# A change to a kernel

A Trainium2 kernel in raw Bass. Each change is traced through the code before it is run; then its result is given, and at the end why.

## The inputs

The reference program's inputs, by name, type and shape:

~~~text
x: float32 [8, 56, 256]
ctx_2048: float32 [8, 1500, 256]
mask_Bx1xSxS2_ff0: float32 [8, 1, 56, 1500]
mask_BxS2_bf1: bool [8, 1500]
mask_BxS2_ik0: int32 [8, 1500]
L0_xattn_Wq: float32 [256, 256]
L0_xattn_bq: float32 [256]
L0_xattn_Wk: float32 [256, 64]
L0_xattn_bk: float32 [64]
L0_xattn_Wv: float32 [256, 64]
L0_xattn_bv: float32 [64]
L0_xattn_Wo: float32 [256, 256]
L0_xattn_bo: float32 [256]
L0_xattn_gamma: float32 [256]
L0_xattn_beta: float32 [256]
L1_xattn_Wq: float32 [256, 256]
L1_xattn_Wk: float32 [256, 256]
L1_xattn_Wv: float32 [256, 256]
L1_xattn_Wo: float32 [256, 256]
L1_xattn_ln_gamma: float32 [256]
L1_xattn_ln_beta: float32 [256]
L1_xattn_gate: float32 [1]
L2_xattn_q_w: float32 [256, 256]
L2_xattn_q_b: float32 [256]
L2_xattn_kv_w: float32 [256, 512]
L2_xattn_kv_b: float32 [512]
L2_xattn_out_w: float32 [256, 256]
L2_xattn_out_b: float32 [256]
L2_xattn_postnorm_w: float32 [256]
L2_xattn_mlp_w1: float32 [256, 1024]
L2_xattn_mlp_b1: float32 [1024]
L2_xattn_mlp_w2: float32 [1024, 256]
L2_xattn_mlp_b2: float32 [256]
L3_xattn_ln1_w: float32 [256]
L3_xattn_ln1_b: float32 [256]
L3_xattn_q_w: float32 [256, 256]
L3_xattn_q_b: float32 [256]
L3_xattn_k_w: float32 [256, 256]
L3_xattn_k_b: float32 [256]
L3_xattn_v_w: float32 [256, 256]
L3_xattn_v_b: float32 [256]
L3_xattn_cproj_w: float32 [256, 256]
L3_xattn_cproj_b: float32 [256]
L3_xattn_ln2_w: float32 [256]
L3_xattn_ln2_b: float32 [256]
L3_xattn_fc_w: float32 [256, 1024]
L3_xattn_fc_b: float32 [1024]
L3_xattn_proj_w: float32 [1024, 256]
L3_xattn_proj_b: float32 [256]
~~~

## The kernel

This version passes the check below. Parts that the changes do not touch are left out, as marked.

~~~python
from contextlib import ExitStack
import concourse.bass as bass
from concourse import mybir
F32 = mybir.dt.float32
F32R = mybir.dt.float32r
BF16 = mybir.dt.bfloat16
U8 = mybir.dt.uint8
I32 = mybir.dt.int32
ALU = mybir.AluOpType
ACT = mybir.ActivationFunctionType
AX = mybir.AxisListType
NB = 8
LQ = 56
LK = 1500
D = 256
KT = D // 128
NT = -(-LK // 128)
LKP = NT * 128
LAST = LK - (NT - 1) * 128
PAIR = 2 * LQ
GW = 8 * LQ
NEG = -float(2.0 ** 100)
GELU_C = 0.044715
GELU_S = 0.7978845608028654
HEADS = (32, 16, 16, 16)
GROUPS = (4, 2, 2, 2)
SCALE = (8 ** -0.5, 0.25, 1.0 / 16, 0.25)
KEYS = (LK, LK, LK + LQ, LK)
KV = (64, 256, 256, 256)
KOFF = (0, 128, 640, 1152)
KVCOLS = 1664
VP = {}
for _name, _n in (("bk0", 1), ("bk2", 2), ("bk3", 2), ("bq0", 4), ("bq2", 2), ("bq3", 2), ("g1", 2), ("b1", 2),
                  ("pw", 2), ("ln1w", 2), ("ln1b", 2), ("ln2w", 2), ("ln2b", 2), ("mb2", 8), ("mb3", 8),
                  ("hm", 8), ("hm0", 8), ("e56", LQ), ("ident", 128)):
    VP[_name] = (sum(n for _, n in VP.values()), _n)
VPW = sum(n for _, n in VP.values())
RP = {n: i for i, n in enumerate(("bv0", "bo0", "g0", "be0", "bv2", "ob2", "b22", "bv3", "cb3", "b23", "bv1"))}
RPN = 10
def units(layer):
    if layer != 2:
        return ((0, 500), (500, 500), (1000, 500))
    return ((0, 390), (390, 390), (780, 388), (1168, 388))
def key_tiles(layer):
    t = [(128 * i, 128) for i in range(NT - 1)] + [(128 * (NT - 1), LAST)]
    return t + [(LK, LQ)] if layer == 2 else t
BEFORE_MAX = (6, 3, 3, 3)
KCHUNKS = ((0, 512), (512, 512), (1024, LK - 1024))
def project_uses():
    def chunk(c):
        return [("at", c, 0), ("at", c, 1), ("k", 1, 0, c), ("k", 1, 1, c), ("v", 1, 2 * c), ("v", 1, 2 * c + 1)]
    keys = lambda l: [("k", l, g, c) for c in range(3) for g in range(2)]
    values = lambda l: [("v", l, j) for j in range(NT // 2)]
    ahead = [("ct", j) for j in range(NT // 2)] + [("k", 0, 0, c) for c in range(3)] + [("v0", j) for j in range(2)]
    return {"c0": chunk(1) + chunk(2), "c1": keys(2), "s2": values(2), "c2": keys(3), "s3": values(3),
            "ahead": ahead, "chunk0": chunk(0)}
CHAIN = {
    "post0": ["ot", "norm_a", "norm_b", "ont", "o"],
    "post1": ["ot", "norm", "ont", "o"],
    "post2": ["ot", "norm", "ont", "o"],
    "post3": ["ot", "norm", "ont", "o"],
    "mlp": ["yt", "up", "down"],
}
def spread(steps, uses):
    out, done = [], 0
    for i, s in enumerate(steps):
        out.append(s)
        want = len(uses) * (i + 1) // len(steps)
        out += [("p", *u) for u in uses[done:want]]
        done = want
    return out
def with_next(steps):
    units = [("s0", *u[1:]) for u in score_steps(0, 0)]
    u = project_uses()
    steps = spread(steps, u["ahead"] + units + [("m0",)] + u["chunk0"])
    steps = [s[1:] if s[0] == "p" and s[1] == "s0" else s for s in steps]
    steps = [("s", *s[1:]) if s[0] == "s0" else ("m", 0, 0) if s == ("p", "m0") else s for s in steps]
    at = steps.index(("p", "ct", NT // 2 - 1))
    return steps[:at + 1] + [("ln",)] + steps[at + 1:]
def score_steps(layer, group):
    return [("s", layer, p, h) for p in range(4 * group, 4 * group + 4) for h in range(len(units(layer)))]
def attend_steps(layer):
    out = []
    for g in range(GROUPS[layer]):
        ahead = score_steps(layer, g + 1) if g + 1 < GROUPS[layer] else []
        nt = len(key_tiles(layer))
        span = nt - BEFORE_MAX[layer]
        for t in range(nt):
            out.append(("t", layer, g, t))
            if t < span:
                out += ahead[len(ahead) * t // span:len(ahead) * (t + 1) // span]
            if ahead and t == span:
                out.append(("m", layer, g + 1))
                out += [("mask",), ("stats",)] if layer == 3 else []
    return out + [("te", layer)]
def batch_order():
    u = project_uses()
    ch = lambda l, names: [("c", l, n) for n in names]
    first = lambda l: spread(score_steps(l, 0), u.get("s%d" % l, [])) + [("m", l, 0)]
    o = attend_steps(0)
    o += spread(ch(0, CHAIN["post0"]) + ch(1, ["xt", "q"]), u["c0"]) + first(1) + attend_steps(1)
    o += spread(ch(1, CHAIN["post1"]) + ch(2, ["xt", "q", "lat"]), u["c1"]) + first(2) + attend_steps(2)
    o += spread(ch(2, CHAIN["post2"]) + ch(2, CHAIN["mlp"]) + ch(3, ["xt", "q"]), u["c2"]) + first(3)
    o += attend_steps(3)
    tail = ch(3, CHAIN["post3"]) + ch(3, CHAIN["mlp"])
    return o + with_next([tail[0], ("bias",), ("xt0",), ("q0",)] + tail[1:])
def first_order():
    return [("mask",), ("stats",), ("bias",), ("xt0",)] + with_next([("q0",)])
ON_PE = {"xt", "q", "lat", "norm", "norm_a", "norm_b", "ont", "o", "yt", "up", "down"}
def fused_attention_kernel(nc, ctx, x, mask0, mask_bool, mask_int, w_kv, w_f, w_mlp, vecs, rows, out):
    with ExitStack() as es:
        def sb(name, shape, dt=F32):
            return es.enter_context(nc.sbuf_tensor(name, shape, dt))
        def pb(name, shape):
            return es.enter_context(nc.psum_tensor(name, shape, F32))
        score = pb("score", [128, 4, 512])
        accum = pb("accum", [128, 512])
        chain = pb("chain", [128, 512])
        proj = pb("proj", [128, 2, 512])
        raw = sb("raw", [128, NT, D])
        ctx_hi = sb("ctx_hi", [128, KT, LKP], F32R)
        ctx_lo = sb("ctx_lo", [128, KT, LKP], F32R)
# ... lines 123 to 127 left out
        k_lo = sb("k_lo", [128, 2, LK + LQ], F32R)
        v0 = sb("v0", [128, NT, 8, 9])
        v = sb("v", [128, NT + 1, 16, 17])
        NPR = 4
        probs = sb("probs", [128, NPR, GW])
        q0_hi = sb("q0_hi", [128, 4 * GW], F32R)
        q_x = sb("q_x", [128, 4 * GW], F32R)
        rawmask = sb("rawmask", [128, LK])
        mask_row = sb("mask_row", [33, LK], BF16)
        mask_b = sb("mask_b", [128, LK], BF16)
        mask_i = sb("mask_i", [128, LK + LQ], BF16)
        key_bias = sb("key_bias", [128, 2, NT + 1])
        wkv_hi = sb("wkv_hi", [128, KT, KVCOLS], F32R)
        wkv_lo = sb("wkv_lo", [128, KT, KVCOLS], F32R)
# ... lines 142 to 151 left out
        xt = sb("xt", [128, KT, LQ])
# ... lines 153 to 157 left out
        hid, hu, ot, qs = probs[:, 0], probs[:, 1], probs[:, 2], probs[:, 2, 0:4 * LQ]
# ... lines 159 to 175 left out
        def vec(name, n=None, p0=0, p1=128):
            a, w = VP[name]
            return vp[p0:p1, a:a + w] if n is None else vp[p0:p1, a + n:a + n + 1]
        def row(name):
            return rp[:, RP[name] * D:(RP[name] + 1) * D]
        ident = vec("ident")
# ... lines 182 to 185 left out
        def sems(*names):
            return [es.enter_context(nc.semaphore(n)) for n in names]
# ... lines 188 to 209 left out
        with nc.Block() as block:
            @block.sync
            def _(sp):
                sp.dma_start(wmlp[:, 0:KT * KVCOLS], w_kv).then_inc(setup_loaded, 16)
                sp.dma_start(vp[:, :], vecs).then_inc(setup_loaded, 16)
                sp.dma_start(rp[:, 0:RPN * D], rows[0:1, 0:RPN * D].broadcast_to([LQ, RPN * D])).then_inc(setup_loaded, 16)
                sp.dma_start(gate[:, :], rows[0:1, RPN * D:RPN * D + 1].broadcast_to([LQ, 1])).then_inc(setup_loaded, 16)
                sp.dma_start(wf[:, :, :, :].rearrange("p a k n -> p (a k n)"), w_f).then_inc(setup_loaded, 16)
                sp.wait_ge(setup_mem, 6)
                sp.dma_start(k0_hi[120:121, :].bitcast(F32), one_row).then_inc(setup_row, 16)
                sp.dma_start(k0_lo[121:122, :].bitcast(F32), one_row).then_inc(setup_row, 16)
                sp.wait_ge(setup_row, 32)
            @block.gpsimd
            def _(pool):
                fills = [(k0_hi[96:128, :].bitcast(F32), 0.0), (k0_lo[96:128, :].bitcast(F32), 0.0), (one_row, 1.0),
                         (ones4[:, :].bitcast(F32), 1.0), (one_bf[:, :], 1.0), (half_pow[:, :], -0.5),
                         (raw[:, NT - 1, :], 0.0),
                         (v0[:, :, :, :], 1.0), (v[:, :, :, :], 1.0),
                         (mask_i[:, LK:LK + LQ], 0.0), (key_bias[:, :, :], 0.0)]
                for n, (tile, value) in enumerate(fills):
                    nc.gpsimd.memset(tile, value).then_inc(setup_mem, 1)
                    pool.wait_ge(setup_mem, n + 1)
            @block.scalar
            def _(act):
                act.wait_ge(setup_loaded, 80)
                nc.scalar.activation(tgate[:, :], gate[:, :], ACT.Tanh).then_inc(setup_gate, 1)
            @block.vector
            def _(dve):
# ... lines 238 to 255 left out
                for k in range(KT):
                    nc.vector.tensor_copy(xt[:, k, :], vec("b1", k).broadcast_to([128, LQ])).then_inc(setup_split, 1)
                e0, _ = VP["e56"]
                eye = vp[64:64 + LQ, e0:e0 + LQ].unsqueeze(1).broadcast_to([LQ, 32, LQ])
                nc.vector.tensor_copy(q0_hi[64:64 + LQ, :].rearrange("p (h q) -> p h q", h=32), eye)\
                    .then_inc(setup_split, 1)
                dve.wait_ge(setup_pe, 2)
                nc.vector.tensor_copy(bk1[:, :], chain[:, 0:2]).then_inc(setup_fold, 1)
                nc.vector.tensor_copy(row("bv1"), chain[0:LQ, 256:512]).then_inc(setup_fold, 1)
            @block.tensor
            def _(pe):
                pe.wait_ge(setup_split, 12)
                w = unscaled
                for g in range(2):
                    for k in range(KT):
                        mm = nc.tensor.matmul(chain[:, g:g + 1], w[:, k, g * 128:(g + 1) * 128],
                                              vec("b1", k), start=(k == 0), stop=(k == KT - 1))
                mm.then_inc(setup_pe, 1)
                for k in range(KT):
                    mm = nc.tensor.matmul(chain[0:LQ, 256:512], xt[:, k, :], w[:, k, 256:512],
                                          start=(k == 0), stop=(k == KT - 1))
                mm.then_inc(setup_pe, 1)
        def turn_block(order, batch, ahead):
# ... lines 279 to 293 left out
            def slot(s):
                n = unit_no[s]
                return score[:, n % 4] if s[2] < 4 else proj[:, n % 2]
            def slot_mates(s):
                n = unit_no[s]
                return [m for u, m in unit_no.items() if m < n and (u[2] < 4) == (s[2] < 4)
                        and (n - m) % (4 if s[2] < 4 else 2) == 0]
            def max_before(s):
                before = [m for m in max_steps if order.index(m) < order.index(s)]
                return before[-1] if before else None
            def units_out_before(s):
                return sum(t[0] == "s" for t in order[:order.index(s)])
            def steps_out_before(s):
                return sum(t[0] == "c" for t in order[:order.index(s)])
# ... lines 308 to 310 left out
            def k_bias(l, g):
                return bk1[:, g:g + 1] if l == 1 else vec("bk%d" % l, g)
            with nc.Block() as block:
                @block.sync
                def _(sp):
                    def move_max(g):
                        sp.wait_ge(max_rows, rows_no[("m", 0, g)])
                        for row, part in ((120, mx0_hi), (121, mx0_lo)):
                            sp.dma_start(q0_hi[row:row + 1, g * GW:(g + 1) * GW].bitcast(F32),
                                         part[:, g, :].bitcast(F32)).then_inc(max_moved, 16)
                    sp.dma_start(x_next[:, :], x[ahead]).then_inc(x_loaded, 16)
                    sp.dma_start(rawmask[64:64 + LQ, :], mask0[ahead]).then_inc(mask_loaded, 16)
                    sp.dma_start(rawmask[0:1, :].bitcast(I32), mask_int[ahead]).then_inc(mask_loaded, 16)
                    sp.dma_start(rawmask[32:33, 0:LK // 4].bitcast(U8), mask_bool[ahead]).then_inc(mask_loaded, 16)
                    if looped:
                        sp.dma_start(wmlp[:, :], w_mlp[0]).then_inc(mlp_loaded, 16)
                        for g in (1, 2, 3):
                            move_max(g)
                        sp.wait_ge(proj_ready, use_no[("p", "at", 2, 1)] + 1)
                    sp.dma_start(raw[:, 0:NT - 1, :],
                                 ctx[ahead][0:128 * (NT - 1), :].rearrange("(t p) d -> p t d", p=128))\
                        .then_inc(ctx_loaded, 16)
                    sp.dma_start(raw[0:LAST, NT - 1, :], ctx[ahead][128 * (NT - 1):LK, :]).then_inc(ctx_loaded, 16)
                    if looped:
                        sp.wait_ge(chain_pe, pe_before[("c", 2, "down")] + 1)
                        sp.dma_start(wmlp[:, :], w_mlp[1]).then_inc(mlp_loaded, 16)
                        sp.wait_ge(chain_out, out_before[("c", 3, "down")] + 1)
                        sp.dma_start(out[batch], ya[:, :]).then_inc(out_stored, 16)
                    move_max(0)
# ... lines 340 to 343 left out
                def _(pool):
                    def rstd(n, o, i, w):
                        pool.wait_ge(var_ready, n)
                        nc.gpsimd.tensor_tensor(o, i, w, ALU.pow).then_inc(rstd_ready, 1)
                        pool.wait_ge(rstd_ready, n)
                    for s in order:
# ... lines 350 to 366 left out
                        if s[0] == "c" and s[1:] in ((0, "o"), (2, "o"), (3, "o")):
                            rstd(norm_no[s[1:]], st[:, 9:10], st[:, 8:9], half_pow[0:LQ, 0:1])
                        if s[0] == "c" and s[1:] == (3, "xt"):
                            rstd(norm_no[(3, "pre")], st[:, 9:10], st[:, 8:9], half_pow[0:LQ, 0:1])
                        if s[0] == "mask":
                            pool.wait_ge(mask_ready, 2)
                            if looped:
# ... lines 374 to 377 left out
                            pool.wait_ge(mask_wide, 2)
                        if s[0] == "stats":
                            rstd(ln_no, crs[:, :], cvar[:, :], half_pow[:, :])
                        if s[0] == "ln":
                            pool.wait_ge(proj_ready, use_no[("p", "ct", NT // 2 - 1)] + 1)
                            pool.wait_ge(shift_ready, 1)
                            for t in range(NT):
                                ins = nc.gpsimd.tensor_scalar(raw[:, t, :], raw[:, t, :], crs[:, t:t + 1],
                                                              cshift[:, t:t + 1], ALU.mult, ALU.add)
                            ins.then_inc(norm_done, 1)
                @block.scalar
                def _(act):
                    def evacuate_hi(s):
                        n = use_no[s]
                        b = n % 2
                        act.wait_ge(proj_ready, n + 1)
                        kind = s[1]
                        if kind in ("ct", "at"):
                            src = proj[:, b, :].rearrange("p (t k c) -> p t k c", t=2, k=KT)
                            if kind == "ct":
                                dst = ctx_hi[:, :, s[2] * 256:(s[2] + 1) * 256]
                            else:
                                dst = a_hi[:, :, s[3] * 256:(s[3] + 1) * 256]
                            nc.scalar.activation(dst.rearrange("p k (t c) -> p t k c", t=2), src, ACT.Copy)\
                                .then_inc(proj_hi, 1)
                        elif kind == "k":
                            l, g, c = s[2:]
                            k, w = KCHUNKS[c]
                            if l == 0:
                                nc.scalar.activation(k0_hi[0:64, k:k + w], proj[0:64, b, 0:w], ACT.Identity,
                                                     bias=vec("bk0", 0, 0, 64)).then_inc(proj_hi, 1)
                            else:
                                nc.scalar.activation(k_hi[:, g, k:k + w], proj[:, b, 0:w], ACT.Identity,
                                                     bias=k_bias(l, g)).then_inc(proj_hi, 1)
                        elif kind == "v0":
                            j = s[2]
                            nc.scalar.activation(v0[:, 6 * j:6 * j + 6, :, 0:8],
                                                 proj[:, b, 0:384].rearrange("p (t h d) -> p t h d", t=6, h=8),
                                                 ACT.Copy).then_inc(proj_free[b], 1)
                        else:
                            j = s[3]
                            nc.scalar.activation(v[:, 2 * j:2 * j + 2, :, 0:16],
                                                 proj[:, b, :].rearrange("p (t h d) -> p t h d", t=2, h=16),
                                                 ACT.Copy).then_inc(proj_free[b], 1)
                    tanh_no = 0
                    for s in order:
                        if s[0] == "p":
                            evacuate_hi(s)
                        elif s[0] == "t":
                            _, l, g, t = s
                            j = steps_before[l] + g * len(key_tiles(l)) + t
                            kt = key_tiles(l)[t][1]
                            act.wait_ge(step_ready, j + 1)
                            if j >= NPR:
                                act.wait_ge(pv_done, j - NPR + 1)
                            bias = 0.0 if l == 0 else key_bias[0:kt, int(l == 2), t:t + 1]
                            nc.scalar.activation(probs[0:kt, j % NPR, :], score[0:kt, j % 4, 0:GW], ACT.Exp,
                                                 bias=bias).then_inc(exp_done, 1)
                        elif s[0] == "c" and s[2] == "up":
                            tanh_no += 1
                            act.wait_ge(act_in, tanh_no)
                            nc.scalar.activation(hu[:, :], hu[:, :], ACT.Tanh, scale=GELU_S).then_inc(act_out, 1)
                @block.vector
                def _(dve):
                    linked = [0]
                    def link(ins):
                        linked[0] += 1
                        ins.then_inc(dve_link, 1)
                        dve.wait_ge(dve_link, linked[0])
                    tt, ts, stt, cp = (nc.vector.tensor_tensor, nc.vector.tensor_scalar,
                                       nc.vector.scalar_tensor_tensor, nc.vector.tensor_copy)
                    def evacuate_lo(s):
                        n, kind = use_no[s], s[1]
                        b = n % 2
                        if kind in ("v", "v0"):
                            return
                        dve.wait_ge(proj_hi, sum(u[1] not in ("v", "v0") for u in uses[:n]) + 1)
                        if kind in ("ct", "at"):
                            src = proj[:, b, :].rearrange("p (t k c) -> p k t c", t=2, k=KT)
# ... lines 457 to 487 left out
                    def max_to_rows(s):
# ... lines 489 to 493 left out
                        if l == 0:
                            cp(mx0_hi[:, g, :], chain[0:4, 0:PAIR]).then_inc(max_rows, 1)
                            dve.wait_ge(max_rows, rows_no[s] - 1)
                            tt(mx0_lo[:, g, :], chain[0:4, 0:PAIR], mx0_hi[:, g, :].bitcast(F32), ALU.subtract)\
                                .then_inc(max_rows, 1)
                        else:
                            tt(diag_max[:, g * GW:(g + 1) * GW].rearrange("p (h c) -> p h c", h=4),
                               chain[0:4, 0:PAIR].unsqueeze(1).broadcast_to([4, 4, PAIR]),
                               vec("ident", None, 0, 4)[:, 0:4].unsqueeze(2).broadcast_to([4, 4, PAIR]),
                               ALU.mult).then_inc(max_rows, 1)
                    def stats(src, n, centred):
                        if centred:
                            link(nc.vector.bn_stats(st[:, 0:6], src))
                            link(nc.vector.bn_aggr(st[:, 6:8], st[:, 0:6]))
                            ts(st[:, 8:9], st[:, 7:8], 1e-6 if n == 1 else 1e-5, None, ALU.add).then_inc(var_ready, 1)
                        else:
                            link(nc.vector.tensor_tensor_reduce(hid[0:LQ, 0:D], src, src, 1.0, 0.0, ALU.mult, ALU.add,
                                                                st[:, 7:8]))
                            ts(st[:, 8:9], st[:, 7:8], 1.0 / D, 1e-6, ALU.mult, ALU.add).then_inc(var_ready, 1)
                        dve.wait_ge(rstd_ready, n)
# ... lines 514 to 537 left out
                    def chain_step(s):
# ... lines 539 to 631 left out
                        last.then_inc(chain_out, 1)
                    def before(s):
                        _, l, name = s
                        if name == "xt":
                            if l in (2, 3):
                                if out_before[s]:
                                    dve.wait_ge(chain_out, out_before[s])
                                ins = tt(xres[:, :], xcur[:, :], row("ob2" if l == 2 else "cb3"), ALU.add)
                                if l == 3:
                                    stats(xcur[:, :], norm_no[(3, "pre")], True)
                                    ts(ya[:, :], xcur[:, :], st[:, 6:7], st[:, 9:10], ALU.subtract, ALU.mult)\
                                        .then_inc(ln1_ready, 1)
                    for s in order:
# ... lines 645 to 662 left out
                        elif s[0] == "mask":
                            dve.wait_ge(mask_loaded, 48)
                            link(cp(k0_hi[64:64 + LQ, :], rawmask[64:64 + LQ, :]))
                            tt(k0_lo[64:64 + LQ, :], rawmask[64:64 + LQ, :], k0_hi[64:64 + LQ, :].bitcast(F32),
                               ALU.subtract).then_inc(mask0_done, 1)
                            ts(mask_row[0:1, :], rawmask[0:1, :].bitcast(I32), 0, NEG, ALU.is_equal, ALU.mult)\
                                .then_inc(mask_ready, 1)
                            ts(mask_row[32:33, :], rawmask[32:33, 0:LK // 4].bitcast(U8), 0, NEG, ALU.is_equal,
                               ALU.mult).then_inc(mask_ready, 1)
                        elif s[0] == "bias":
                            dve.wait_ge(bias_ready, 1)
                            if looped:
                                dve.wait_ge(exp_done, steps_before[4])
                            for m in range(2):
                                src = (score[:, 0], chain)[m]
                                cp(key_bias[:, m, 0:NT - 1], src[:, 0:NT - 1])
                                ins = cp(key_bias[0:LAST, m, NT - 1:NT], src[0:LAST, NT - 1:NT])
                            ins.then_inc(bias_done, 1)
                        elif s[0] == "stats":
                            dve.wait_ge(ctx_loaded, 32)
                            for t in range(NT):
                                ins = nc.vector.bn_stats(cst[:, t, :], raw[:, t, :])
                            link(ins)
                            for t in range(NT):
                                ins = nc.vector.bn_aggr(cmv[:, t, :], cst[:, t, :])
                            link(ins)
                            ts(cvar[:, :], cmv[:, :, 1], 1e-5, None, ALU.add).then_inc(var_ready, 1)
                        elif s[0] == "ln":
                            dve.wait_ge(rstd_ready, ln_no)
                            stt(cshift[:, :], cmv[:, :, 0], -1.0, crs[:, :], ALU.mult, ALU.mult)\
                                .then_inc(shift_ready, 1)
                @block.tensor
                def _(pe):
                    mm = nc.tensor.matmul
                    def mm3(o, lh, ll, rh, rl, first=True, last=True):
                        mm(o, lh, rh, start=first, stop=False)
                        mm(o, ll, rh, start=False, stop=False)
                        return mm(o, lh, rl, start=False, stop=last)
                    def project(s):
                        n, kind = use_no[s], s[1]
                        b = n % 2
                        if n >= 2:
                            pe.wait_ge(proj_free[b], n // 2)
                        if kind in ("ct", "at"):
                            if kind == "ct":
                                pe.wait_ge(ctx_loaded, 32)
                            elif s[2] == 0:
                                pe.wait_ge(norm_done, 1)
                            t0 = 2 * s[2] if kind == "ct" else 4 * s[2] + 2 * s[3]
                            for t in range(2):
                                for k in range(KT):
                                    ins = nc.tensor.transpose(proj[:, b, (2 * t + k) * 128:(2 * t + k + 1) * 128],
                                                              raw[:, t0 + t, k * 128:(k + 1) * 128], ident)
                        elif kind == "k":
                            l, g, c = s[2:]
                            k0, w = KCHUNKS[c]
                            m = min(KV[l], 128)
                            if l == 1:
                                sh, sl, at = a_hi, a_lo, 0
                                wait_lo(("p", "at", c, 1))
                            else:
                                sh, sl, at = ctx_hi, ctx_lo, k0
                                if l == 0:
                                    wait_lo(("p", "ct", NT // 2 - 1))
                            o = KOFF[l] + g * 128
                            for k in range(KT):
                                ins = mm3(proj[0:m, b, 0:w], wkv_hi[:, k, o:o + m], wkv_lo[:, k, o:o + m],
                                          sh[:, k, at:at + w], sl[:, k, at:at + w], k == 0, k == KT - 1)
                        else:
                            if kind == "v0":
                                l, tiles, o = 0, range(6 * s[2], 6 * s[2] + 6), KOFF[0] + 64
                            else:
                                l, tiles, o = s[2], range(2 * s[3], 2 * s[3] + 2), KOFF[s[2]] + 256
                            for i, t in enumerate(tiles):
                                if l == 1:
                                    sh, sl, at = a_hi, a_lo, (t % 4) * 128
                                else:
                                    sh, sl, at = ctx_hi, ctx_lo, t * 128
                                w = KV[l]
                                for k in range(KT):
                                    ins = mm3(proj[:, b, i * w:(i + 1) * w], sh[:, k, at:at + 128],
                                              sl[:, k, at:at + 128], wkv_hi[:, k, o:o + w], wkv_lo[:, k, o:o + w],
                                              k == 0, k == KT - 1)
                        ins.then_inc(proj_ready, 1)
                    def wait_lo(s):
                        n = use_no[s]
                        pe.wait_ge(proj_free[n % 2], n // 2 + 1)
                        pe.wait_ge(proj_free[1 - n % 2], (n + 1) // 2)
                    def last_use_before(s):
                        done = [t for t in order[:order.index(s)] if t[0] == "p"]
                        return done[-1] if done else None
                    def score_unit(s):
                        _, l, p, h = s
                        bank = slot(s)
                        if p == 0 and h == 0:
                            if l:
                                pe.wait_ge(exp_done, steps_before[l])
                                pe.wait_ge(chain_out, out_before[("c", l, "q")] + 1)
                                if l == 2:
                                    pe.wait_ge(chain_out, out_before[("c", 2, "lat")] + 1)
                                wait_lo(("p", "k", l, 1, 2))
                            else:
                                pe.wait_ge(bias_done, 1)
                                pe.wait_ge(q0_out, 2)
                                wait_lo(("p", "k", 0, 0, 2))
                        elif p == 4 and h == 0:
                            use = last_use_before(s)
                            if use:
                                wait_lo(use)
                        if slot_mates(s):
                            pe.wait_ge(unit_read, slot_mates(s)[-1] + 1)
                        c, w = units(l)[h]
                        o = bank[0:PAIR, 0:w]
                        if l == 0:
                            q = q0_hi[0:120, p * PAIR:(p + 1) * PAIR]
                            mm(o, q, k0_hi[0:120, c:c + w], start=True, stop=False)
                            ins = mm(o, q, k0_lo[0:120, c:c + w], start=False, stop=True)
                        else:
                            ins = mm(o, q_x[:, p * PAIR:(p + 1) * PAIR], k_hi[:, p // 4, c:c + w],
                                     start=True, stop=True)
                        ins.then_inc(unit_ready, 1)
                    def turn_max(s):
                        _, l, g = s
                        pe.wait_ge(max_ready, max_no[s])
                        if chain_steps and steps_out_before(s):
                            pe.wait_ge(chain_out, steps_out_before(s))
                        if max_no[s] > 1:
                            pe.wait_ge(max_rows, rows_no[max_steps[max_no[s] - 2]])
                        nc.tensor.transpose(chain[0:4, 0:PAIR], neg_max[:, 4 * g:4 * g + 4], ident[0:PAIR, 0:PAIR])\
                            .then_inc(max_turned, 1)
                    opened = [None, set()]
                    def scores_t(l, g, t):
                        j = steps_before[l] + g * len(key_tiles(l)) + t
                        k, kn = key_tiles(l)[t]
                        if t == 0:
                            if l:
                                pe.wait_ge(max_rows, rows_no[("m", l, g)])
                            elif g:
                                pe.wait_ge(max_moved, 32 * g)
                        if l and g == 0 and t == 0:
                            pe.wait_ge(qlo_ready, q_no[l])
                            pe.wait_ge(unit_read, units_out_before(("m", l, 0)))
                            wait_lo(("p", "v", l, NT // 2 - 1))
                            pe.wait_ge(chain_out, out_before[("c", l - 1, "ot")] + 1)
                        if j - steps_before[l] >= 4:
                            pe.wait_ge(exp_done, j - 3)
                        o = score[0:kn, j % 4, 0:GW]
                        if l == 0:
                            q = q0_hi[0:122, g * GW:(g + 1) * GW]
                            mm(o, k0_hi[0:122, k:k + kn], q, start=True, stop=False)
                            mm(o, k0_lo[0:122, k:k + kn], q, start=False, stop=False)
                            ins = mm(o, k0_hi[0:64, k:k + kn], q_x[0:64, g * GW:(g + 1) * GW],
                                     start=False, stop=True)
                        else:
                            mm3(o, k_hi[:, g, k:k + kn], k_lo[:, g, k:k + kn],
                                q_x[:, g * GW:(g + 1) * GW], q_x[:, (2 + g) * GW:(3 + g) * GW], True, False)
                            ins = mm(o, ones4[:, 0:kn], diag_max[:, g * GW:(g + 1) * GW], start=False, stop=True)
                        ins.then_inc(step_ready, 1)
                    def values(l, g, t):
                        j = steps_before[l] + g * len(key_tiles(l)) + t
                        kn = key_tiles(l)[t][1]
                        if opened[0] != l:
                            opened[:] = l, set()
                        pe.wait_ge(exp_done, j + 1)
                        parts, hd, vt = (4, 8, v0) if l == 0 else (8, 16, v)
                        w = GW // parts
                        for i in range(parts):
                            n = g * parts + i
                            h = n // 2 if l == 0 else n
                            quad, c = n % 4, (n // 4) * w
                            ins = mm(accum[32 * quad:32 * quad + hd + 1, c:c + w], vt[0:kn, t, h, :],
                                     probs[0:kn, j % NPR, i * w:(i + 1) * w],
                                     start=quad not in opened[1], stop=(t == len(key_tiles(l)) - 1),
                                     skip_group_check=True)
                            opened[1].add(quad)
                        ins.then_inc(pv_done, 1)
                    lagging = [s[1:] for s in order if s[0] == "t"]
                    def chain_part(s):
                        _, l, name = s
                        if name not in ON_PE:
                            return
                        if name == "xt":
                            if l == 3:
                                pe.wait_ge(ln1_ready, 1)
                        if out_before[s]:
                            pe.wait_ge(chain_out, out_before[s])
                        if l == 3 and max_before(s):
                            pe.wait_ge(max_rows, rows_no[max_before(s)])
                        if name in ("norm", "norm_a", "norm_b"):
                            base = 4 if name == "norm_b" else 0
                            for c in range(4):
                                ins = nc.tensor.transpose(chain[0:LQ, c * 128:(c + 1) * 128],
                                                          ot[:, (base + c) * LQ:(base + c + 1) * LQ], ident)
                        elif name in ("xt", "ont", "yt"):
                            src = xcur if name == "xt" and l != 3 else ya
                            for k in range(KT):
                                ins = nc.tensor.transpose(chain[:, k * LQ:(k + 1) * LQ],
                                                          src[:, k * 128:(k + 1) * 128], ident[0:LQ, 0:LQ])
                        elif name == "o":
                            for k in range(KT):
                                ins = mm(chain[0:LQ, 0:D], xt[:, k, :], wo[l][:, k, :], start=(k == 0),
                                         stop=(k == KT - 1))
                        elif name == "q":
                            for g in range(2):
                                for k in range(KT):
                                    ins = mm(chain[:, g * LQ:(g + 1) * LQ], wq[l][:, k, g * 128:(g + 1) * 128],
                                             xt[:, k, :], start=(k == 0), stop=(k == KT - 1))
                        elif name == "lat":
                            o = KOFF[2]
                            for g in range(2):
                                for k in range(KT):
                                    mm3(chain[:, g * LQ:(g + 1) * LQ], wkv_hi[:, k, o + g * 128:o + (g + 1) * 128],
                                        wkv_lo[:, k, o + g * 128:o + (g + 1) * 128], xt_hi[:, k, :], xt_lo[:, k, :],
                                        k == 0, k == KT - 1)
                            for k in range(KT):
                                ins = mm3(chain[0:LQ, 256:512], xt_hi[:, k, :], xt_lo[:, k, :],
                                          wkv_hi[:, k, o + 256:o + 512], wkv_lo[:, k, o + 256:o + 512],
                                          k == 0, k == KT - 1)
                        elif name == "up":
                            pe.wait_ge(mlp_loaded, 16 if l == 2 else 32)
                            for t in range(8):
                                for k in range(KT):
                                    ins = mm(chain[:, t * LQ:(t + 1) * LQ], up_w[:, k, t * 128:(t + 1) * 128],
                                             xt[:, k, :], start=(k == 0), stop=(k == KT - 1))
                        elif name == "down":
                            for t in range(8):
                                ins = mm(chain[0:LQ, 0:D], hid[:, t * LQ:(t + 1) * LQ], down_w[:, t, :],
                                         start=(t == 0), stop=(t == 7))
                        ins.then_inc(chain_pe, 1)
                    for s in order:
                        if s[0] == "p":
                            project(s)
                        elif s[0] == "s":
                            score_unit(s)
                        elif s[0] == "m":
                            turn_max(s)
                        elif s[0] == "t":
                            scores_t(*s[1:])
                            n = lagging.index(s[1:])
                            if n >= 2 and lagging[n - 2][0] == s[1]:
                                values(*lagging[n - 2])
                        elif s[0] == "te":
                            for step in [t for t in lagging if t[0] == s[1]][-2:]:
                                values(*step)
                        elif s[0] == "c":
                            chain_part(s)
                        elif s[0] == "xt0":
                            pe.wait_ge(x_loaded, 16)
                            for k in range(KT):
                                ins = nc.tensor.transpose(score[:, 2, k * LQ:(k + 1) * LQ],
                                                          x_next[:, k * 128:(k + 1) * 128], ident[0:LQ, 0:LQ])
                            ins.then_inc(q0_pe, 1)
                        elif s[0] == "q0":
                            pe.wait_ge(q0_out, 1)
                            for g in range(4):
# ... lines 918 to 920 left out
                            ins.then_inc(q0_pe, 1)
                        elif s[0] == "bias":
                            if chain_steps and looped:
                                pe.wait_ge(chain_out, steps_out_before(s))
                                pe.wait_ge(exp_done, steps_before[4])
                            pe.wait_ge(mask_ready, 2)
                            for m, (tile, p) in enumerate(((mask_row, 32), (mask_row, 0))):
                                for t, (k, kn) in enumerate(key_tiles(0)):
                                    ins = mm((score[:, 0], chain)[m][0:kn, t:t + 1], tile[p:p + 1, k:k + kn],
                                             one_bf[p:p + 1, :], start=True, stop=True)
                            ins.then_inc(bias_ready, 1)
# ... lines 932 to 935 left out
def kernel(**inputs):
# ... lines 937 to 940 left out
    P = lambda l, n: a["L%d_xattn_%s" % (l, n)]
# ... lines 942 to 977 left out
    args = [nc.dram_tensor(n + "_dram", v.shape, mybir.dt.from_np(v.dtype), kind="ExternalInput").ap()
            for n, v in arrays.items()]
    out = nc.dram_tensor("out_dram", (NB, LQ, D), F32, kind="ExternalOutput").ap()
# ... lines 981 to 984 left out
~~~

## The check

Each version is built for the chip and then run in the instruction-level simulator with its race detector on. The run must end, and the outputs must be finite and agree with the reference within bounds. A version can fail by a data race, a semaphore race, a deadlock, NaN or inf, wrong values, a read of memory that it has not written, or a refusal by the build. The simulator fills memory that was never written with NaN and refuses most reads of bytes that still belong to an earlier tile.

## Change 1, to the kernel above

~~~diff
--- before.py
+++ after.py
@@ -26,7 +26,7 @@
 GROUPS = (4, 2, 2, 2)
 SCALE = (8 ** -0.5, 0.25, 1.0 / 16, 0.25)
 KEYS = (LK, LK, LK + LQ, LK)
-KV = (64, 256, 256, 256)
+KV = (128, 256, 256, 256)
 KOFF = (0, 128, 640, 1152)
 KVCOLS = 1664
 VP = {}
@@ -46,37 +46,22 @@
     return t + [(LK, LQ)] if layer == 2 else t
 BEFORE_MAX = (6, 3, 3, 3)
 KCHUNKS = ((0, 512), (512, 512), (1024, LK - 1024))
-def project_uses():
-    def chunk(c):
-        return [("at", c, 0), ("at", c, 1), ("k", 1, 0, c), ("k", 1, 1, c), ("v", 1, 2 * c), ("v", 1, 2 * c + 1)]
-    keys = lambda l: [("k", l, g, c) for c in range(3) for g in range(2)]
-    values = lambda l: [("v", l, j) for j in range(NT // 2)]
-    ahead = [("ct", j) for j in range(NT // 2)] + [("k", 0, 0, c) for c in range(3)] + [("v0", j) for j in range(2)]
-    return {"c0": chunk(1) + chunk(2), "c1": keys(2), "s2": values(2), "c2": keys(3), "s3": values(3),
-            "ahead": ahead, "chunk0": chunk(0)}
-CHAIN = {
-    "post0": ["ot", "norm_a", "norm_b", "ont", "o"],
-    "post1": ["ot", "norm", "ont", "o"],
-    "post2": ["ot", "norm", "ont", "o"],
-    "post3": ["ot", "norm", "ont", "o"],
-    "mlp": ["yt", "up", "down"],
-}
-def spread(steps, uses):
+def project(*use):
+    return ("p", *use)
+def keys_of(layer):
+    return [project("k", layer, g, c) for g in range(KV[layer] // 128) for c in range(len(KCHUNKS))]
+def values_of(layer):
+    return [project("v", layer, j) for j in range(NT // 2)]
+def chunk_of_layer1(c):
+    return [project("at", c, 0), project("at", c, 1), project("k", 1, 0, c), project("k", 1, 1, c),
+            project("v", 1, 2 * c), project("v", 1, 2 * c + 1)]
+def fill(steps, work, room):
+    assert len(steps) == len(room) and sum(room) == len(work), (len(steps), len(room), sum(room), len(work))
     out, done = [], 0
-    for i, s in enumerate(steps):
-        out.append(s)
-        want = len(uses) * (i + 1) // len(steps)
-        out += [("p", *u) for u in uses[done:want]]
-        done = want
+    for s, n in zip(steps, room):
+        out += [s] + work[done:done + n]
+        done += n
     return out
-def with_next(steps):
-    units = [("s0", *u[1:]) for u in score_steps(0, 0)]
-    u = project_uses()
-    steps = spread(steps, u["ahead"] + units + [("m0",)] + u["chunk0"])
-    steps = [s[1:] if s[0] == "p" and s[1] == "s0" else s for s in steps]
-    steps = [("s", *s[1:]) if s[0] == "s0" else ("m", 0, 0) if s == ("p", "m0") else s for s in steps]
-    at = steps.index(("p", "ct", NT // 2 - 1))
-    return steps[:at + 1] + [("ln",)] + steps[at + 1:]
 def score_steps(layer, group):
     return [("s", layer, p, h) for p in range(4 * group, 4 * group + 4) for h in range(len(units(layer)))]
 def attend_steps(layer):
@@ -93,19 +78,38 @@
                 out.append(("m", layer, g + 1))
                 out += [("mask",), ("stats",)] if layer == 3 else []
     return out + [("te", layer)]
+def first_scores(layer, work, before, after):
+    units = score_steps(layer, 0)
+    n = len(work) - before - after
+    room = [n * (i + 1) // len(units) - n * i // len(units) for i in range(len(units))]
+    return (fill(units, work[:n], room) + work[n:n + before] + [("m", layer, 0)] + work[n + before:])
 def batch_order():
-    u = project_uses()
-    ch = lambda l, names: [("c", l, n) for n in names]
-    first = lambda l: spread(score_steps(l, 0), u.get("s%d" % l, [])) + [("m", l, 0)]
+    def chain(*names):
+        return [("c", int(n[0]), n[1:]) for n in names]
     o = attend_steps(0)
-    o += spread(ch(0, CHAIN["post0"]) + ch(1, ["xt", "q"]), u["c0"]) + first(1) + attend_steps(1)
-    o += spread(ch(1, CHAIN["post1"]) + ch(2, ["xt", "q", "lat"]), u["c1"]) + first(2) + attend_steps(2)
-    o += spread(ch(2, CHAIN["post2"]) + ch(2, CHAIN["mlp"]) + ch(3, ["xt", "q"]), u["c2"]) + first(3)
-    o += attend_steps(3)
-    tail = ch(3, CHAIN["post3"]) + ch(3, CHAIN["mlp"])
-    return o + with_next([tail[0], ("bias",), ("xt0",), ("q0",)] + tail[1:])
+    work = chunk_of_layer1(1) + chunk_of_layer1(2)
+    o += fill(chain("0ot", "0norm_a", "0norm_b", "0ont", "0o", "1xt", "1q"), work[:9], C0)
+    o += first_scores(1, work[9:], 1, 1) + attend_steps(1)
+    work = keys_of(2) + values_of(2)
+    o += fill(chain("1ot", "1norm", "1ont", "1o", "2xt", "2q", "2lat"), work[:8], C1)
+    o += first_scores(2, work[8:], 1, 1) + attend_steps(2)
+    work = keys_of(3) + values_of(3)
+    o += fill(chain("2ot", "2norm", "2ont", "2o", "2yt", "2up", "2down", "3xt", "3q"), work[:9], C2)
+    o += first_scores(3, work[9:], 1, 1) + attend_steps(3)
+    c = chain("3ot", "3norm", "3ont", "3o", "3yt", "3up", "3down")
+    return o + fill([c[0], ("bias",), c[1], ("xt0",), ("q0",)] + c[2:], next_batch(), C3)
 def first_order():
-    return [("mask",), ("stats",), ("bias",), ("xt0",)] + with_next([("q0",)])
+    work = next_batch()
+    return [("mask",), ("stats",), ("bias",), ("xt0",), ("q0",)] + work
+def next_batch():
+    units = score_steps(0, 0)
+    return ([project("ct", j) for j in range(NT // 2)] + [("ln",)] + [project("k", 0, 0, c) for c in range(3)]
+            + [project("v0", j) for j in range(2)] + units[:10] + chunk_of_layer1(0)[:2] + units[10:]
+            + chunk_of_layer1(0)[2:3] + [("m", 0, 0)] + chunk_of_layer1(0)[3:])
+C0 = (1, 1, 1, 1, 3, 1, 1)
+C1 = (1, 1, 0, 1, 1, 2, 2)
+C2 = (1, 1, 0, 2, 0, 2, 2, 0, 1)
+C3 = (2, 1, 2, 2, 2, 1, 6, 6, 5, 4)
 ON_PE = {"xt", "q", "lat", "norm", "norm_a", "norm_b", "ont", "o", "yt", "up", "down"}
 def fused_attention_kernel(nc, ctx, x, mask0, mask_bool, mask_int, w_kv, w_f, w_mlp, vecs, rows, out):
     with ExitStack() as es:
@@ -404,6 +408,7 @@
                             l, g, c = s[2:]
                             k, w = KCHUNKS[c]
                             if l == 0:
+                                nc.scalar.activation(rawmask[64:128, k:k + w], proj[64:128, b, 0:w], ACT.Copy)
                                 nc.scalar.activation(k0_hi[0:64, k:k + w], proj[0:64, b, 0:w], ACT.Identity,
                                                      bias=vec("bk0", 0, 0, 64)).then_inc(proj_hi, 1)
                             else:
@@ -698,7 +703,7 @@
                         mm(o, lh, rh, start=first, stop=False)
                         mm(o, ll, rh, start=False, stop=False)
                         return mm(o, lh, rl, start=False, stop=last)
-                    def project(s):
+                    def project_use(s):
                         n, kind = use_no[s], s[1]
                         b = n % 2
                         if n >= 2:
@@ -716,7 +721,7 @@
                         elif kind == "k":
                             l, g, c = s[2:]
                             k0, w = KCHUNKS[c]
-                            m = min(KV[l], 128)
+                            m = 128
                             if l == 1:
                                 sh, sl, at = a_hi, a_lo, 0
                                 wait_lo(("p", "at", c, 1))
@@ -728,12 +733,17 @@
                             for k in range(KT):
                                 ins = mm3(proj[0:m, b, 0:w], wkv_hi[:, k, o:o + m], wkv_lo[:, k, o:o + m],
                                           sh[:, k, at:at + w], sl[:, k, at:at + w], k == 0, k == KT - 1)
+                        elif kind == "v0":
+                            if s[2] == 0:
+                                wait_lo(("p", "k", 0, 0, 2))
+                            for i in range(6):
+                                k, kn = key_tiles(0)[6 * s[2] + i]
+                                ins = nc.tensor.transpose(proj[0:kn, b, i * 64:(i + 1) * 64],
+                                                          rawmask[64:128, k:k + kn],
+                                                          ident[64:128, 64:128])
                         else:
-                            if kind == "v0":
-                                l, tiles, o = 0, range(6 * s[2], 6 * s[2] + 6), KOFF[0] + 64
-                            else:
-                                l, tiles, o = s[2], range(2 * s[3], 2 * s[3] + 2), KOFF[s[2]] + 256
-                            for i, t in enumerate(tiles):
+                            l, o = s[2], KOFF[s[2]] + 256
+                            for i, t in enumerate((2 * s[3], 2 * s[3] + 1)):
                                 if l == 1:
                                     sh, sl, at = a_hi, a_lo, (t % 4) * 128
                                 else:
@@ -760,7 +770,7 @@
                                 pe.wait_ge(chain_out, out_before[("c", l, "q")] + 1)
                                 if l == 2:
                                     pe.wait_ge(chain_out, out_before[("c", 2, "lat")] + 1)
-                                wait_lo(("p", "k", l, 1, 2))
+                                wait_lo(("p", "k", l, 0, 2))
                             else:
                                 pe.wait_ge(bias_done, 1)
                                 pe.wait_ge(q0_out, 2)
@@ -802,7 +812,6 @@
                         if l and g == 0 and t == 0:
                             pe.wait_ge(qlo_ready, q_no[l])
                             pe.wait_ge(unit_read, units_out_before(("m", l, 0)))
-                            wait_lo(("p", "v", l, NT // 2 - 1))
                             pe.wait_ge(chain_out, out_before[("c", l - 1, "ot")] + 1)
                         if j - steps_before[l] >= 4:
                             pe.wait_ge(exp_done, j - 3)
@@ -823,6 +832,8 @@
                         kn = key_tiles(l)[t][1]
                         if opened[0] != l:
                             opened[:] = l, set()
+                            if l:
+                                wait_lo(("p", "v", l, NT // 2 - 1))
                         pe.wait_ge(exp_done, j + 1)
                         parts, hd, vt = (4, 8, v0) if l == 0 else (8, 16, v)
                         w = GW // parts
@@ -891,7 +902,7 @@
                         ins.then_inc(chain_pe, 1)
                     for s in order:
                         if s[0] == "p":
-                            project(s)
+                            project_use(s)
                         elif s[0] == "s":
                             score_unit(s)
                         elif s[0] == "m":
~~~

### Trace

1. Diff by hunk.
- `KV[0]` becomes 128.
- The order builders are rewritten: `fill`, `first_scores`, `batch_order`, `next_batch`, `C0`..`C3`. They move steps around the `proj`, `chain` and `score` banks.
- ACT gains a copy of `proj[64:128, b, 0:w]` into `rawmask[64:128, k:k+w]`.
- `project` inside the block is renamed `project_use`, with `m = 128`.
- The `v0` use becomes six transposes out of `rawmask`.
- The wait in `score_unit` names `("p","k",l,0,2)` in place of group 1.
- The wait on `("p","v",l,5)` moves from `scores_t` to `values`.

2. Do the counts in `fill` agree? `C0` has 7 entries summing to 9, against 7 steps and `work[:9]`. `C1` has 7 summing to 8, against `work[:8]`. `C2` has 9 summing to 9. `next_batch` holds 6 ct + ln + 3 k + 2 v0 + 10 units + 2 at + 2 units + 1 k + m + 3 = 31. `C3` has 10 entries and 2+1+2+2+2+1+6+6+5+4 = 31. The assertion holds everywhere.

3. Is the new V path sound in its values? `KOFF[0]` is 0, and the old code took V at `KOFF[0] + 64`, so columns 0:128 give K in rows 0:64 and V transposed in rows 64:128. ACT copies chunks 0:512, 512:1024 and 1024:1500, so all 1500 columns of rows 64:128 are written, rows 120:128 included. The transpose takes a `[64, kn]` input with `ident[64:128, 64:128]`, itself a 64x64 identity on the same partitions, and gives `[kn, 64]`. Everything is fp32. The Trainium skill (TensorE: Matmul & The Clock Gate) gives transpose as `in.T @ identity` and allows an operand start at 64.

4. Does tile 11 leave unwritten PSUM? There kn = 92, so partitions 92:128 of columns 320:384 are not written by that transpose, while ACT reads all 128 partitions. In the first block v0 j=1 is use 10, bank 0; use 8, k chunk 2, wrote bank 0 on 128 partitions and 476 columns. The bytes are old but finite, and `vt[0:kn, ...]` never reads those rows of `v0`.

5. Could ACT's copy overwrite the mask rows before DVE reads them? The k uses come after `wait_lo(("p", "ct", NT // 2 - 1))`, whose increments follow DVE's ct work, itself after the `mask` step in DVE order. The increments in `evacuate_lo` are partly left out. On the other side, `wait_lo(("p", "k", 0, 0, 2))` precedes the v0 transposes. `proj_hi` is raised by the activation directly after the new copy on ACT's FIFO queue, and DVE waits on it before its lo pass. This pair is closed by those two waits.

6. Does the narrower `wait_lo(("p", "k", l, 0, 2))` expose group 1? Units p = 0..3 read `k_hi[:, 0]` only. At `p == 4 and h == 0` PE waits for the last use before it, which also frees the `proj` banks that those units write. In layer 1, 9 uses go into the chain, ending at k(1,0,2); k(1,1,2) goes after the last unit, v(1,4) before `m`, v(1,5) after it. `scores_t` for g = 1 comes after that p = 4 wait, so `k_lo[:, 1]` is ready too.

7. Does moving the v wait leave anything uncovered? `values` is the only reader of `v`, and its first call per layer takes the `opened[0] != l` branch with `wait_lo(("p", "v", l, NT // 2 - 1))`. For l = 0, the v0 results were made in the preceding block. Nothing is lost.

8. Now the tail, expanded by hand from `C3`: `3ot, ct0, ct1, bias, ct2, 3norm, ct3, ct4, xt0, ct5, ln, q0, k0, k1, 3ont, k2, 3o, ...`. The old list was `tail[0], bias, xt0, q0, tail[1:]`, so `3norm` came after `q0`. It now comes before `xt0`. Which waits went with that place? `q0` begins with `pe.wait_ge(q0_out, 1)`, for the evacuation of xt0. That wait stood between the bias matmuls and any later chain write; who increments it is left out.

9. What does `bias` touch? PE writes `(score[:, 0], chain)[m][0:kn, t:t + 1]`, so for m = 1 it writes `chain[0:128, 0:11]` and `chain[0:92, 11]`, then increments `bias_ready`. DVE waits `bias_ready` >= 1 and copies `src[:, 0:NT - 1]` and `src[0:LAST, NT - 1:NT]` out of `chain`, then raises `bias_done`. On PE, `bias_done` is waited only in `score_unit`, in the l = 0 branch, which comes after `3o`.

10. What does `3norm` touch? `nc.tensor.transpose(chain[0:LQ, c * 128:(c + 1) * 128], ...)` for c = 0..3, so it overwrites `chain[0:56, 0:512]`, including columns 0:12 that DVE is copying. Does any PE wait before it cover DVE's copies?
- `pe.wait_ge(chain_out, out_before[s])`: the definition is left out, but `chain_out` is raised by chain steps, and the last one before `3norm` is `3ot`, which DVE does before `bias`. The bias branch is printed and raises only `bias_done`.
- `pe.wait_ge(max_rows, rows_no[max_before(s)])`: the last `m` before it lies in layer 3's attend, earlier than `bias`.
- The `ct2` use between them: 36 uses precede ct0 in a looped block, so ct2 is n = 38, bank 0, and waits `proj_free[0]` >= 19, meaning ct0 is evacuated. DVE does ct0 before `bias`.
- `ctx_loaded` comes from a DMA.
None of them comes after DVE's bias copies.

11. Might PE's own order save it? PE order puts `3norm` after the bias matmuls only, and says nothing of DVE. After `bias_ready`, DVE makes four copies, two per bank, with `chain` last (m = 1), while PE has four ct2 transposes and then norm. The Trainium skill (PSUM, Partial Sum Buffer) states that a TensorE write beside a VectorE access in one bank and quadrant is not arbitrated and raises a collision; here quadrants 0 and 1 of `chain` are shared. Thus write after read on columns 0:12 is unordered, on every looped block. A late DVE would also get transposed `ot` data as key bias.

12. Remaining places. `first_order` has `bias, xt0, q0` with no chain step, so the first block is clean. `xt0` writes `score[:, 2]`, another bank than `score[:, 0]`. `m` now follows `3down` and waits `steps_out_before`, which includes it. The `q0` lines are partly left out and are not judged.

13. Weighing: the new V path, the counts and the moved waits hold. The moved `3norm` has no wait behind the bias copies out of `chain`, and the missing order does not depend on timing. The forecast is a data race between PE's norm transposes and DVE's bias copies in the first looped block; wrong key bias values would be only a consequence.

Verdict before the run: it fails with a data race (chance of passing: 10 in 100).

### Result

The version failed with a data race.

~~~text
PsumBankConflict: PSUM bank conflict (core 0): PE WRITE(chain) and the earlier DVE READ(chain) both use PSUM bank 5, partitions 0-31, and nothing orders them: the earlier instruction is DVE instruction #459 and engine PE is only synchronized with DVE instructions through #453.
Prior Instruction I-1716 : DVE TensorCopy out=[dt.float32@key_bias_set+24:[[26, 92], [1, 1]]] in=[dt.float32@chain_set+11:[[512, 92], [1, 1]]]  update:S[bias_done]++1
Current Instruction I-4134 :  PE Matmult wait:S[max_rows]>=12 out=[dt.float32@chain_set:[[512, 56], [1, 128]]] in=[dt.float32@vp_set+115:[[243, 128], [1, 128]], dt.float32@probs_set+896:[[1792, 128], [1, 56]]] start_tensor_calc=True stop_tensor_calc=True is_transpose=True tile_size=(128, 64) tile_position=(0, 0) 
~~~

## Trying a fix

Step 10 found this. The message's PE write is `3norm`'s first transpose, waiting only `max_rows` >= 12; DVE #459 is the 92-row copy of `chain` column 11 that raises `bias_done`. PE is synchronized only through #453. PE must wait for `bias_done` before writing `chain` again.

~~~diff
--- before.py
+++ after.py
@@ -858,4 +858,6 @@
                         if out_before[s]:
                             pe.wait_ge(chain_out, out_before[s])
+                        if ("bias",) in order[:order.index(s)]:
+                            pe.wait_ge(bias_done, 1)
                         if l == 3 and max_before(s):
                             pe.wait_ge(max_rows, rows_no[max_before(s)])
~~~

`bias_done` is raised by DVE's last bias copy, so every chain write after `bias` now follows all four copies. No cycle appears: DVE needs only `bias_ready`, earlier exponentials and uses that PE issued before `3norm`. The count of 1 matches `score_unit`, and the new order stays. The remaining risk is a second fault in left-out evacuations of `xt0` and `q0`, or in the new V path; it looks modest. Chance of passing: 77 in 100.

The patched version passed the check.

The run confirms that the missing wait was the only fault the check finds; the patched version was not run on a chip. The patch cures the fault: `3norm` now follows DVE's `bias` copies, giving up only their overlap, and the new order stays. Its repeats at later `chain_part` steps add no order. The `max_rows` >= 12 in the message is the wait that the transpose itself carries; `chain_part` also has a `chain_out` wait under `if out_before[s]:`, and that one covers no `bias` copy either. No other printed place needs mending.

## Why change 1 failed

The rule comes from the Trainium skill's page "PSUM — Partial Sum Buffer": a TensorE write and a VectorE read in one bank and quadrant must be kept apart, since the hardware does not arbitrate.

Before the change, `spread` placed 12 of its 30 entries before `3norm`. The twelfth was `("s", 0, 0, 0)`, whose `pe.wait_ge(bias_done, 1)` carried the order. `C3` puts that unit after `3o`.

A chip could report a collision and read wrong bias values; not run.

The trace in hindsight. The forecast was right. Steps 9 to 11 decided it: each PE wait before the norm transposes was matched to work that does not follow the `bias` copies. Recounted: `C3` sums to 31 over 10 steps, and `ct2` is use 38 and waits for 19 in bank 0. Step 8 is incomplete: it named the `q0_out` wait and missed that, in the old order, the first score unit with its `pe.wait_ge(bias_done, 1)` also stood before `3norm`.

Step 8 left the increment of `q0_out` open, step 10 the definition of `out_before`, and step 5 rested partly on `evacuate_lo`. The patched version passed, so the transposed V path and the moved waits of steps 3 to 7 raise nothing in the simulator; the chip was not run.

To carry over. When a step list is reordered so that a PE write into a shared PSUM bank moves ahead of steps that contained waits, check that a wait still covers every earlier access by another engine to the same bank and quadrant.
